# A change to a kernel

A Trainium2 kernel in raw Bass. Each change is traced through the code before it is run; then its result is given, and at the end why.

## The inputs

The reference program's inputs, by name, type and shape:

~~~text
L0_attn_x: float32 [2, 1024, 128]
L0_attn_W_q: float32 [128, 128]
L0_attn_W_k: float32 [128, 128]
L0_attn_W_v: float32 [128, 128]
L0_attn_W_o: float32 [128, 128]
L0_ffn_ln_gamma: float32 [128]
L0_ffn_ln_beta: float32 [128]
L0_ffn_fc1_q: int32 [128, 512]
L0_ffn_fc1_scales: float32 [1, 512]
L0_ffn_fc1_bias: float32 [512]
L0_ffn_fc2_q: int32 [512, 128]
L0_ffn_fc2_scales: float32 [4, 128]
L0_ffn_fc2_bias: float32 [128]
L1_attn_ln_gamma: float32 [128]
L1_attn_ln_beta: float32 [128]
L1_attn_Wq: float32 [128, 128]
L1_attn_bq: float32 [128]
L1_attn_Wk: float32 [128, 128]
L1_attn_bk: float32 [128]
L1_attn_Wv: float32 [128, 128]
L1_attn_bv: float32 [128]
L1_attn_Wo: float32 [128, 128]
L1_attn_bo: float32 [128]
L1_attn_mu: float32 [1, 1, 1, 1]
L1_ffn_w_gate: int32 [384, 128]
L1_ffn_w_up: int32 [384, 128]
L1_ffn_w_down: int32 [128, 384]
L2_attn_norm1_g: float32 [128]
L2_attn_norm1_b: float32 [128]
L2_attn_qkv_w: float32 [384, 128]
L2_attn_proj_w: float32 [128, 128]
L2_attn_proj_b: float32 [128]
L2_attn_norm2_g: float32 [128]
L2_attn_norm2_b: float32 [128]
L2_attn_fc1_w: float32 [512, 128]
L2_attn_fc1_b: float32 [512]
L2_attn_fc2_w: float32 [128, 512]
L2_attn_fc2_b: float32 [128]
L2_ffn_gate_w: float32 [16, 128]
L2_ffn_gate_bias: float32 [16]
L2_ffn_gate_proj: float32 [16, 176, 128]
L2_ffn_up_proj: float32 [16, 176, 128]
L2_ffn_down_proj: float32 [16, 128, 176]
L2_ffn_shared_gate_w: float32 [352, 128]
L2_ffn_shared_up_w: float32 [352, 128]
L2_ffn_shared_down_w: float32 [128, 352]
L3_attn_Wq: float32 [128, 128]
L3_attn_bq: float32 [128]
L3_attn_Wk: float32 [128, 128]
L3_attn_bk: float32 [128]
L3_attn_Wv: float32 [128, 128]
L3_attn_bv: float32 [128]
L3_attn_Wo: float32 [128, 128]
L3_attn_bo: float32 [128]
L3_ffn_Wr: float32 [128, 8]
L3_ffn_br: float32 [8]
L3_ffn_W1: float32 [8, 128, 512]
L3_ffn_b1: float32 [8, 512]
L3_ffn_W2: float32 [8, 512, 128]
L3_ffn_b2: float32 [8, 128]
~~~

## The kernel

This version passes the check below. Parts that the changes do not touch are left out, as marked.

~~~python
import concourse.bass as bass
from concourse import mybir
from contextlib import ExitStack
F32 = mybir.dt.float32
BF16 = mybir.dt.bfloat16
F32R = mybir.dt.float32r
I32 = mybir.dt.int32
ALU = mybir.AluOpType
ACT = mybir.ActivationFunctionType
AX = mybir.AxisListType
P = 128
D = 128
# ... lines 13 to 17 left out
NC = TOK // CH
# ... lines 19 to 24 left out
QH = S // CH
# ... lines 26 to 42 left out
E3, F3 = 8, 512
# ... lines 44 to 51 left out
def sandwich(nc, x, w, cols, rows, rope, fc1q, fc2q, s2row, l1int, l2fc, r2w, r2b, moe2,
             r3b, moe3a, moe3b, consts, out):
    ctx = ExitStack()
    with ctx:
# ... lines 56 to 62 left out
        with nc.sbuf_tensor("SHARED", [P, NARENA + TOK], F32) as shared:
            pass
        ROUNDED = [(a, b, sb(f"ROUNDED{a}", [P, b - a], F32R)) for a, b in zip(PIECES, PIECES[1:])]
# ... lines 66 to 97 left out
        def bank(i, a=0, b=CH):
            return PS[:, i * CH + a:i * CH + b]
# ... lines 100 to 114 left out
        def rounded(at, n):
            a, b, piece = [x for x in ROUNDED if x[0] <= at < x[1]][0]
            assert at + n <= b
            return piece[:, at - a:at - a + n]
# ... lines 119 to 154 left out
        y_ready = sem("y_ready")
# ... lines 156 to 168 left out
        class Edge:
            def __init__(self, name, slot=None, y=None, y_at=(4, 5, 6, 7), t_at=(0, 1, 0, 1), add=None,
                         inner=False, turn=True, eps2=None, keep=False, scale=1.0, bias=None, split=False,
                         pool_apply=()):
                self.name, self.slot, self.y, self.y_at, self.t_at = name, slot, y, y_at, t_at
                self.add, self.inner, self.turn, self.eps2, self.keep = add, inner, turn, eps2, keep
                self.scale, self.bias, self.split, self.pool_apply = scale, bias, split, pool_apply
                self.norm_y = slot is not None
            def stream(self):
                return XH if self.inner else X
            def count(self, c, counted):
                return sum(counted(edges[n]) for n, k in ORDER[:ORDER.index((self.name, c)) + 1])
            def n_y(self, c):
                return self.count(c, lambda e: e.norm_y)
            def n_x(self, c):
                return self.count(c, lambda e: e.turn)
            def n_keep(self, c):
                return self.count(c, lambda e: e.keep)
            def n_scale(self, c):
                return sum(edges[n].turn and k not in edges[n].pool_apply
                           for n, k in ORDER[:ORDER.index((self.name, c)) + 1])
            def y_tile(self, t):
                if self.add is not None:
                    return tile(XH, t)
                return bank(self.y_at[t // TPC], t % TPC * D, t % TPC * D + D)
            def wait_y(self, eng, c):
                eng.wait_ge(self.y, c + 1 if self.inner else self.n_y(c))
# ... lines 196 to 199 left out
        def four(c):
            return slice(c * TPC, c * TPC + TPC)
# ... lines 202 to 208 left out
        def dve_y(dve, own, e, c):
            e.wait_y(dve, c)
            if e.add is not None:
                own.wait()
                own.link(dve.scalar_tensor_tensor(out=chunk(XH, c), in0=bank(e.y_at[c]), scalar=e.add,
                                                  in1=chunk(XH, c), op0=ALU.mult, op1=ALU.add))
            dve_stats(dve, own, STY, MVY[:, e.slot], e.y_tile, c).then_inc(y_var, 1)
        def dve_x(dve, own, e, c):
# ... lines 217 to 223 left out
            elif e.inner:
                e.wait_y(dve, c)
                own.wait()
                own.link(dve.tensor_tensor(chunk(XH, c), chunk(XH, c), bank(e.y_at[c]), ALU.add))
# ... lines 228 to 244 left out
        def dve_edge(dve, own, e, before=lambda c: None):
# ... lines 246 to 259 left out
        def pool_x(own, e, c):
# ... lines 261 to 266 left out
            if c in e.pool_apply:
# ... lines 268 to 285 left out
        def act_apply(act, e, c):
            act.wait_ge(x_scale, e.n_scale(c))
            for t in tiles(c):
                ins = act.activation(tile(XN, t), tile(e.stream(), t), ACT.Identity, scale=RSX[:, t:t + 1],
                                     bias=NBX[:, t:t + 1])
            ins.then_inc(xn_ready, 1)
        def act_turned(act, e, c):
            act.wait_ge(xt_ready, e.n_x(c))
            src = bank(e.t_at[c])
            if e.split:
# ... lines 296 to 302 left out
        def act_edge(act, e):
            for s in range(NC + 1):
                if s < NC:
                    act_apply(act, e, s)
                if 0 <= s - 1 < NC:
                    act_turned(act, e, s - 1)
        def act_rolled(act, e, stage):
            act_apply(act, e, 0)
            for c in range(NC):
                act_turned(act, e, c)
                if c + 1 < NC:
                    act_apply(act, e, c + 1)
                stage(c)
        def pe_turn_x(pe, e, c):
            pe.wait_ge(xn_ready, e.n_x(c))
            for t in tiles(c):
                ins = pe.transpose(bank(e.t_at[c], t % TPC * D, t % TPC * D + D), tile(XN, t), ident[:, :])
# ... lines 320 to 326 left out
        A = {}
        def sems(L, names):
            for nm in names.split():
# ... lines 330 to 349 left out
        def pool_bias_rows(own):
            pool = own.eng
            pool.wait_ge(c_in, 48)
            for n, (src, rest, dst) in enumerate(((RWS, RW1, RW0), (RW1, RWS, RB[:, :]))):
# ... lines 354 to 383 left out
        def pe_qkv0(pe):
# ... lines 385 to 387 left out
            for c in range(NC):
# ... lines 389 to 396 left out
                for m, name in enumerate(("q0", "qs0", "k0", "ks0")):
# ... lines 398 to 404 left out
        def dve_rope(dve, L, i0, i1):
            for i in range(i0, i1):
                c, m = divmod(i, 2)
                pos = slice((c % QH) * CH, (c % QH) * CH + CH)
# ... lines 409 to 490 left out
        def sp_stack_second(sp, L):
            sp.wait_ge(A[L, "part2"], 2 * NC)
            for dst, parts in QK_ROWS:
                m = 0 if dst is qx else 1
                for t, part in enumerate(parts):
# ... lines 496 to 527 left out
        def pe_y(pe, t, pairs, bias, at=4 * CH, ready=None):
# ... lines 529 to 531 left out
            for n, (a, b) in enumerate(pairs):
                ins = pe.matmul(dst, a, b, start=bias is None and n == 0,
                                stop=n == len(pairs) - 1 and (bias is None or t % TPC == TPC - 1))
            if t % TPC == TPC - 1:
                ins.then_inc(ready or y_ready, 1)
        def act_attention_end(act, L, at, chunks=(2, 3)):
# ... lines 538 to 543 left out
        MAXES = [(0, 0), (6, 1), (2, 0), (7, 1), (6, 0), (5, 0), (5, 1), (4, 1), (4, 0), (7, 0), (3, 0), (1, 0)]
# ... lines 545 to 550 left out
        def max_cols(j):
            qt, hi = MAXES[j]
            return (qt + 1) * P - CH if hi else min(CH, (qt + 1) * P)
# ... lines 554 to 567 left out
        def pe_max(pe, slots, m):
            g, u = divmod(m, NMAX)
# ... lines 570 to 573 left out
            j, p = divmod(u, 2)
            qt, hi = MAXES[j]
            n = max_cols(j)
            diag = qt // TPC == hi
# ... lines 578 to 580 left out
            for x in range(2):
                r = slice(64 * x, 64 * x + ROWS)
                ins = pe.matmul(PS[:, slot(k, x):slot(k, x) + n], q[r, p, qt * P:qt * P + P],
                                key[r, p, hi * CH:hi * CH + n], start=True, stop=not diag)
            for half in range(2 if diag else 0):
                at = n - P + half * 64
                for x in range(2):
                    r = slice(64 * x, 64 * x + 64)
# ... lines 589 to 591 left out
        def dve_max(dve, slots, m):
            g, u = divmod(m, NMAX)
            if g >= NG:
                return
            j, p = divmod(u, 2)
            qt, hi = MAXES[j]
            k = slots.take()
            dve.wait_ge(A[0, "a_mm"], k + 1)
            dst = NMH[g % 2][:, 2 * p:2 * p + 2, qt - TPC:qt - TPC + 1] if hi else NM[g % 2][:, 2 * p:2 * p + 2, qt:qt + 1]
# ... lines 601 to 638 left out
        def pe_scores(pe, g, s, p):
# ... lines 640 to 642 left out
            for x in range(2):
                n = HG * (NSTEP * g + s) + 2 * p + x
                at = RING0[n % 3]
                r = slice(64 * x, 64 * x + ROWS + SHIFT0)
# ... lines 647 to 650 left out
                r = slice(64 * x, 64 * x + 64)
# ... lines 652 to 665 left out
        def pe_weighted(pe, t, part):
            g, s = divmod(t, NSTEP)
# ... lines 668 to 685 left out
        def act_out0(act, n):
            g, qh = divmod(n, QH)
# ... lines 688 to 709 left out
        def turn_due(m):
            g, u = divmod(m, NMAX)
# ... lines 712 to 730 left out
        def dve_beside_attend0(dve, own, g, s):
# ... lines 732 to 745 left out
            if g == 7 and s in (9, 10):
                c = s - 9
                dve.wait_ge(xt_ready, e.n_x(c))
                dve.tensor_scalar(chunk(hT, c), bank(e.t_at[c]), e.scale, e.bias, ALU.mult, ALU.add).then_inc(h_ready, 1)
# ... lines 750 to 844 left out
        NTH = {tile: v for v, tile in enumerate(SCORED)}
        GATES = [(n // 2, j) for n, j in SCORED if n % 2]
        SLOT = {tile: w for w, tile in enumerate(GATES)}
        def pe_tile(pe, n, j):
# ... lines 849 to 856 left out
            for f in range(a, b):
                kt, h = divmod(f, HG)
                r = slice(64 * (h % 2), 64 * (h % 2) + rows)
# ... lines 860 to 1067 left out
        MG = arena(3584, R2 * P)
        MU = arena(6784, R2 * P)
        MD = arena(9984, R2 * P)
        WB5 = [arena(13184 + CH * i, CH) for i in range(3)] + [arena(32256, CH)]
        M3A = arena(14784, E3 * F3)
        M3B = arena(18880, E3 * F3)
        WB7 = [arena(14208, CH), arena(32256, CH), arena(22976, CH)]
        SEM7 = (2, 3, 0)
        MGH, MUH = rounded(14784, R2 * P), rounded(14784 + R2 * P, R2 * P)
        MDH = rounded(0, R2 * P)
        MGL, MUL, MDL = [rounded(3584 + R2 * P * i, R2 * P) for i in range(3)]
        M3AH, M3BH = rounded(3584, E3 * F3), rounded(3584 + E3 * F3, E3 * F3)
        M3AL, M3BL = rounded(14784, E3 * F3), rounded(14784 + E3 * F3, E3 * F3)
# ... lines 1081 to 1093 left out
        def sp_late(sp):
# ... lines 1095 to 1103 left out
            for part, e0, e1 in ((3, 0, 2), (4, 2, 4), (5, 4, E3)):
                k = slice(e0 * F3, e1 * F3)
                gm = SHARED5 - (-e1 * F3 // P)
                um = SHARED5 - (-(18880 - 17984 + e1 * F3) // P)
                early.setdefault(min(gm, R2) if part < 5 else R2, []).append(("gm", part, M3A[:, k], moe3a[:, k]))
                early.setdefault(min(um, R2), []).append(("um", part, M3B[:, k], moe3b[:, k]))
# ... lines 1110 to 1143 left out
        def pe_ffn_unit(pe, n, w1, u):
            if u >= 2:
                pe.wait_ge(A[n, "f_act"], u - 1)
            c, m = divmod(u, 4)
            pe.matmul(bank(FB[n][u % 2]), w1[:, m * P:m * P + P], chunk(hT, c), start=True, stop=True)\
              .then_inc(A[n, "f_mm"], 1)
        def pe_ffn_down(pe, n, w2, hid, bias, c):
            pe.wait_ge(A[n, "f_act"], 4 * c + 4)
            for i in range(TPC):
                pe_y(pe, TPC * c + i, [(hid[c % 2][:, m, i * P:i * P + P], w2[:, m * D:m * D + D])
                                       for m in range(4)], bias)
        def act_ffn(act, n, c, hid, func, scale, bias):
            if c >= 2:
                act.wait_ge(y_ready, YB[n] + c - 1)
            for u in range(4 * c, 4 * c + 4):
                act_ffn_unit(act, n, u, hid, func, scale, bias)
        def act_ffn_unit(act, n, u, hid, func, scale, bias):
            c, m = divmod(u, 4)
# ... lines 1162 to 1174 left out
        def pe_glu_gate(pe, n):
            c, m = divmod(n, M3)
# ... lines 1177 to 1181 left out
        def pe_glu_up(pe, n):
            c, m = divmod(n, M3)
# ... lines 1184 to 1197 left out
        def dve_glu(dve, n):
            c, m = divmod(n, M3)
            dve.wait_ge(A[3, "sg"], n + 1)
            dve.wait_ge(A[3, "mm"], n + 1)
            if m == 0 and c >= 2:
                dve.wait_ge(y_ready, YB[3] + c - 1)
# ... lines 1204 to 1458 left out
        def act_first_between(act):
# ... lines 1460 to 1472 left out
            act_apply(act, e1, 2)
            act_turned(act, e1, 2)
            act_apply(act, e1, 3)
            act.wait_ge(y_ready, YB[1] + 1)
# ... lines 1477 to 1481 left out
            act_apply(act, e2, 0)
            act.wait_ge(y_ready, YB[1] + 2)
            silu(12)
            silu(13)
            act_apply(act, e2, 1)
# ... lines 1487 to 1504 left out
            act_apply(act, e2, 2)
# ... lines 1506 to 1510 left out
            act_apply(act, e2, 3)
            act_turned(act, e2, 3)
        def act_between(act):
# ... lines 1514 to 1524 left out
            act_apply(act, e3, 2)
# ... lines 1526 to 1528 left out
            act_apply(act, e3, 3)
# ... lines 1530 to 1532 left out
            act_apply(act, e4, 0)
# ... lines 1534 to 1536 left out
            act_apply(act, e4, 1)
# ... lines 1538 to 1544 left out
            act_apply(act, e4, 2)
            act_apply(act, e4, 3)
# ... lines 1547 to 1556 left out
            act_apply(act, e4b, 0)
            act_turned(act, e4b, 0)
            act_apply(act, e4b, 1)
# ... lines 1560 to 1566 left out
            act_apply(act, e4b, 2)
            gelu(4)
            act_apply(act, e4b, 3)
# ... lines 1570 to 1573 left out
            act.wait_ge(y_ready, YB[4] + 1)
            gelu(8)
            act_apply(act, e5, 0)
# ... lines 1577 to 1580 left out
            act.wait_ge(y_ready, YB[4] + 2)
# ... lines 1582 to 1584 left out
            act_apply(act, e5, 1)
# ... lines 1586 to 1741 left out
        def owners(r):
            k = ORDER5[r]
            cuts = [(e, max(k * P, e * I2), min(k * P + P, e * I2 + I2)) for e in range(E2)]
            return [(e, slice(a - k * P, z - k * P)) for e, a, z in cuts if a < z]
# ... lines 1746 to 1749 left out
        def sp_weights5(sp, c, r):
            n = weighted(R2 * c + r)
            slot = n % len(WB5)
            if n >= len(WB5):
                k, j = divmod(n - len(WB5), R2 - SHARED5)
# ... lines 1755 to 1758 left out
        def weights_landed5(c, r):
            n = weighted(R2 * c + r)
            done = [(k, j) for k in range(NC) for j in range(SHARED5, R2)][0:n + 1]
            return n % len(WB5), 16 * sum(len(owners(j)) for m, (k, j) in enumerate(done) if m % len(WB5) == n % len(WB5))
# ... lines 1763 to 1772 left out
        def dve_route5_a(dve, own, b):
            top1, top2, low, best, gs, gr = G5
            pair = CMP5[0].rearrange("p t g k -> p (t g k)")
            hi, lo = [pair[:, 64 * i:64 * i + 64].rearrange("p (n j) -> p n j", j=2) for i in range(2)]
# ... lines 1777 to 1781 left out
            dve.tensor_tensor(hi, v[:, :, 0:2], v[:, :, 2:4], ALU.max)
            own.link(dve.tensor_tensor(lo, v[:, :, 0:2], v[:, :, 2:4], ALU.min))
            dve.tensor_tensor(flat[0], hi[:, :, 0], hi[:, :, 1], ALU.max)
            dve.tensor_tensor(flat[1], hi[:, :, 0], hi[:, :, 1], ALU.min)
            own.link(dve.tensor_tensor(flat[2], lo[:, :, 0], lo[:, :, 1], ALU.max))
# ... lines 1787 to 1827 left out
        for nm in ("htl", "w", "w_own", "gm", "um", "sg", "t", "p", "hi", "h", "dm", "ot"):
# ... lines 1829 to 1837 left out
        def pool_split_weights(pool, stage, n, raw, hi, rest):
            pool.tensor_copy(hi, raw).then_inc(A[stage, "w_own"], 1)
            pool.wait_ge(A[stage, "w_own"], n + 1)
            pool.tensor_tensor(rest, raw, hi.bitcast(F32), ALU.subtract).then_inc(A[stage, "w"], 1)
# ... lines 1842 to 1846 left out
        W5 = {piece: n for n, piece in enumerate(SPLITS5)}
        def weighted(i):
            c, r = divmod(i, R2)
            return (R2 - SHARED5) * c + max(0, r - SHARED5)
        def pool_split5(pool, m, k):
            raw, hi, rest = dict(g=(MG, MGH, MGL), u=(MU, MUH, MUL), d=(MD, MDH, MDL))[m]
            at = slice(k * RP * P, (k + 1) * RP * P)
            pool_split_weights(pool, 5, W5[m, k], raw[:, at], hi[:, at], rest[:, at])
# ... lines 1855 to 1871 left out
        def pe_turn_y(pe, e, c, src, ready, n):
            pe.wait_ge(ready, n)
            for t in tiles(c):
                ins = pe.transpose(bank(e.y_at[c], t % TPC * D, t % TPC * D + D), tile(src, t), ident[:, :])
            ins.then_inc(y_ready, 1)
# ... lines 1877 to 1881 left out
        def gate5(eng, i):
            c, r = divmod(i, R2)
# ... lines 1884 to 1887 left out
        def pe_moe5(pe):
            def down(i):
                c, r = divmod(i, R2)
                pe.wait_ge(A[5, "hi"], i + 1)
# ... lines 1892 to 1897 left out
                k = slice(ORDER5[r] * D, ORDER5[r] * D + D)
                pe_hidden_parts(pe, bank(5), (MDH[:, k], MDL[:, k]), (HD5[i % LAG5], HL5[i % LAG5]),
                                r == 0, r == R2 - 1, A[5, "h"], i + 1).then_inc(A[5, "dm"], 1)
            def gate(i):
                c, r = divmod(i, R2)
                k = slice(ORDER5[r] * P, ORDER5[r] * P + P)
# ... lines 1904 to 1911 left out
            for i in range(N5):
                c, r = divmod(i, R2)
                x = (chunk(hR, c), chunk(HTL[5], c))
                k = slice(ORDER5[r] * P, ORDER5[r] * P + P)
# ... lines 1916 to 1973 left out
        def act_moe5(act):
            def upper(i):
# ... lines 1976 to 1978 left out
                act.activation(HD5[i % LAG5], up_bank5(i), ACT.Copy).then_inc(A[5, "hi"], 1)
# ... lines 1980 to 1990 left out
            for i in range(N5):
                c, r = divmod(i, R2)
# ... lines 1993 to 2001 left out
        def act_beside_moe5(act, c, r):
            if c == 0 and r == 0:
                act_turn_weights5(act, 0)
            if c == 0 and r == 3:
                act_apply(act, edges[5], 2)
            if c == 0 and r == 4:
                act_apply(act, edges[5], 3)
# ... lines 2009 to 2016 left out
            if c and r == (17 if c == 3 else 9):
                act_apply(act, edges[6], c - 1)
            if c and r == (21 if c == 3 else 12):
                act_turned(act, edges[6], c - 1)
            if c == 3 and r in (5, 6):
                act_apply(act, edges[7], r - 5)
# ... lines 2023 to 2038 left out
        def dve_moe5(dve, own):
            def rest(i):
                dve.wait_ge(A[5, "hi"], i + 1)
                dve.tensor_tensor(HL5[i % LAG5], up_bank5(i), HD5[i % LAG5].bitcast(F32), ALU.subtract)\
                   .then_inc(A[5, "h"], 1)
            for i in range(N5):
                c, r = divmod(i, R2)
# ... lines 2046 to 2055 left out
                c1, r1 = divmod(i + 1, R2)
                if i + 1 < N5 and r1 >= SHARED5 and not gate_on_pool5(c1, r1):
                    gate5(dve, i + 1)
                dve_beside_moe5(dve, own, c, r)
            rest(N5 - 1)
        def dve_beside_moe5(dve, own, c, r):
            if c == 0 and r == 0:
                dve_x(dve, own, edges[5], 2)
            if c == 0 and r == 1:
                dve_x(dve, own, edges[5], 3)
            if c == 0 and r == 12:
                dve_route5_a(dve, own, 1)
            if c == 0 and r == 15:
                dve_route5_b(dve, own, 1)
            if c == 0 and r == 18:
                dve_route5_c(dve, own, 1)
            if c == 0 and r == 21:
                dve_route5_d(dve, own, 1)
            if c and r == (12 if c == 3 else 5):
                dve_y(dve, own, edges[6], c - 1)
            if c and r == (14 if c == 3 else 6):
                dve_x(dve, own, edges[6], c - 1)
            if c in (1, 2) and r == 15:
                dve_lin_features(dve, c - 1, 0)
            if c in (1, 2) and r == 18:
                dve_lin_features(dve, c - 1, 1)
            if c == 2 and r == 20:
                dve_lin_kv(dve, 0)
            if c == 3 and r == 0:
                dve_y(dve, own, edges[7], 0)
            if c == 3 and r == 1:
                dve_y(dve, own, edges[7], 1)
            if c == 3 and r == 2:
                dve_x(dve, own, edges[7], 0)
            if c == 3 and r == 3:
                dve_x(dve, own, edges[7], 1)
            if c == 3 and r == 10:
                dve_logits7(dve, 0)
                dve_logits7(dve, 1)
            if c == 3 and r == 11:
                dve_route7_a(dve, own, 0)
            if c == 3 and r == 13:
                dve_route7_b(dve, own, 0)
            if c == 3 and r == 15:
                dve_route7_b2(dve, own, 0)
            if c == 3 and r == 17:
                dve_route7_c(dve, own, 0)
        def pool_moe5(pool, pw):
            for i in range(N5):
                c, r = divmod(i, R2)
                if gate_on_pool5(c, r):
                    if not gate_on_pool5(c, r - 1) and i > SHARED5:
                        pool.wait_ge(A[5, "t"], weighted(i))
                    gate5(pool, i)
                pool_beside_moe5(pw, c, r)
        def pool_beside_moe5(pw, c, r):
            if c and r == (13 if c == 3 else 6):
                pool_y(pw, edges[6], c - 1)
            if c and r == (15 if c == 3 else 7):
                pool_x(pw, edges[6], c - 1)
            if c == 3 and r in (1, 2):
                pool_y(pw, edges[7], r - 1)
            if c == 3 and r in (3, 4):
                pool_x(pw, edges[7], r - 3)
        def pool_from_moe5(pool, pw):
            pool.wait_ge(late_in[3], 16 * N_LATE[3])
            pool_split7(pool, 0)
            pool_rest_of_h(pool, 7, 0)
            pool_rest_of_h(pool, 7, 1)
            pool_split7(pool, 1)
            pool_y(pw, edges[6], 3)
            pool_x(pw, edges[6], 3)
            pool.wait_ge(late_in[4], 16 * N_LATE[4])
            pool_split7(pool, 2)
            pool_split7(pool, 3)
            pool.wait_ge(late_in[5], 16 * N_LATE[5])
            for e in range(4, E3):
                pool_split7(pool, e)
            for c in range(2, 4):
                pool_y(pw, edges[7], c)
            for c in range(2, 4):
# ... lines 2137 to 2148 stand in the diff
        RING7 = LAG7 + 1
        HM7 = (0, 1, 2, 5)
        GE7 = [spare[:, 512 * i:512 * i + 512] for i in range(4)] + [arena(2560, 512)]
        HG7 = [rounded(512 * i, 512) for i in range(RING7)]
        HL7 = [work_rounded(512 * i, 512) for i in (0, 1, 2, 3, 9)]
        YE7 = [work(2048 + 512 * i, 512) for i in range(2)]
        CA7 = work(3072, 512)
        CB7 = work(3584, 512)
        CC7 = work(4096, 512)
        ACC7 = arena(11776, TOK)
        M7 = E3 * 4
        N7 = M7 * NC
        def grid7(i, e):
            at = S + D + i * KT * E3
            return QSF[:, at:at + KT * e].rearrange("p (t e) -> p t e", e=e)
        SC7, SEL7, U7, V7, W7_, BEST7, MX7 = [grid7(i, E3) for i in range(6)] + [grid7(6, 2)]
        def pe_logits7(pe, c):
            pe.wait_ge(h_ready, edges[7].n_x(c))
            for t in tiles(c):
                at = t % TPC * E3
                ins = pe.matmul(bank(6 + c % QH, at, at + E3), tile(XH, t), R3W, start=True, stop=True)
            ins.then_inc(A[7, "lg"], 1)
        def dve_logits7(dve, c):
            dve.wait_ge(A[7, "lg"], c + 1)
            k = slice(c % QH * TPC, c % QH * TPC + TPC)
            dve.tensor_tensor(SC7[:, k], bank(6 + c % QH, 0, TPC * E3).rearrange("p (t e) -> p t e", e=E3),
                              R3B.unsqueeze(1).broadcast_to([P, TPC, E3]), ALU.add).then_inc(A[7, "lgs"], 1)
        def dve_route7_a(dve, own, b):
            dve.wait_ge(A[7, "lgs"], QH * b + QH)
            own.link(dve.tensor_reduce(out=MX7[:, :, 0:1], in_=SC7, axis=AX.X, op=ALU.max))
            dve.tensor_tensor(SC7, SC7, MX7[:, :, 0:1].broadcast_to([P, KT, E3]), ALU.subtract)\
               .then_inc(A[7, "sc"], 1)
        def dve_route7_b(dve, own, b):
            dve.wait_ge(A[7, "sc2"], 2 * b + 1)
            own.link(dve.tensor_reduce(out=MX7[:, :, 0:1], in_=SC7, axis=AX.X, op=ALU.add))
            own.link(dve.reciprocal(MX7[:, :, 1:2], MX7[:, :, 0:1]))
            own.link(dve.tensor_tensor(SC7, SC7, MX7[:, :, 1:2].broadcast_to([P, KT, E3]), ALU.mult))
            dve_top_k(dve, own, SC7, E3, 2, SEL7, BEST7, (U7, V7, W7_), KT)
        def dve_route7_b2(dve, own, b):
            dve_top_k_ties(dve, own, SC7, E3, 2, SEL7, BEST7, (U7, V7, W7_), KT)
            dve.tensor_tensor(SC7, SC7, BEST7[:, :, 0:1].broadcast_to([P, KT, E3]), ALU.subtract)\
               .then_inc(A[7, "sc"], 1)
        def dve_route7_c(dve, own, b):
            dve.wait_ge(A[7, "sc2"], 2 * b + 2)
            own.link(dve.tensor_tensor(SEL7, SEL7, SC7, ALU.mult))
            own.link(dve.tensor_reduce(out=MX7[:, :, 0:1], in_=SEL7, axis=AX.X, op=ALU.add))
            own.link(dve.reciprocal(MX7[:, :, 1:2], MX7[:, :, 0:1]))
            for h in range(QH):
                k = slice(h * TPC, h * TPC + TPC)
                ins = dve.tensor_tensor(CW7[b][:, :, h], SEL7[:, k], MX7[:, k, 1:2].broadcast_to([P, TPC, E3]), ALU.mult)
            ins.then_inc(A[7, "cw"], 1)
        def act_route7(act, b, i):
            flat = SC7.rearrange("p t e -> p (t e)")
            act.wait_ge(A[7, "sc"], 2 * b + i + 1)
            act.activation(flat, flat, ACT.Exp).then_inc(A[7, "sc2"], 1)
        def pe_turn_weights7(pe, b):
            pe.wait_ge(A[7, "cw"], b + 1)
            for k in range(TPC):
                ins = pe.transpose(bank(6, k * P, k * P + P)[0:QH * E3], CW7[b][:, k].rearrange("p h e -> p (h e)"),
                                   ident[:, :])
            ins.then_inc(A[7, "cwT"], 1)
        def act_turn_weights7(act, b):
            act.wait_ge(A[7, "cwT"], b + 1)
            if b:
                act.wait_ge(A[5, "wx"], 16 * (B + b))
            act.activation(WT7, bank(6)[0:QH * E3], ACT.Copy).then_inc(A[7, "cwTs"], 1)
        def sp_weights_out7(sp, b):
            sp.wait_ge(A[7, "cwTs"], b + 1)
            sp.dma_start(wx7[QH * E3 * b:QH * E3 * (b + 1)], WT7).then_inc(A[5, "wx"], 16)
            sp.wait_ge(A[5, "wx"], 16 * (B + b + 1))
        def sp_weights7(sp, n):
            slot = n % len(WB7)
            if n >= len(WB7):
                sp.wait_ge(A[7, "cc"], n - len(WB7) + 1)
            sp.dma_start(WB7[slot], wx7[n:n + 1].broadcast_to([P, CH])).then_inc(w5_in[SEM7[slot]], 16)
        def weights_landed7(n):
            slot = n % len(WB7)
            stage5 = [len(owners(j)) for k in range(NC) for j in range(SHARED5, R2)][SEM7[slot]::len(WB5)]
            return w5_in[SEM7[slot]], 16 * (sum(stage5) + n // len(WB7) + 1)
        def summed(n):
            c, e = divmod(n, E3)
            return (E3 - 1) * c + e
        def pe_moe7(pe):
            pe.wait_ge(A[7, "cwTs"], 1)
            pe_turn_y(pe, edges[6], 3, OT5, A[5, "ot"], NC)
# ... lines 2234 to 2255 stand in the diff
                    pe_parts(pe, bank(HM7[i % len(HM7)]), (M3AH[:, at], M3AL[:, at]), (chunk(hR, c), chunk(HTL[7], c)),
                             True, True).then_inc(A[7, "hm"], 1)
                if LAG7 <= i < N7 + LAG7:
                    second(i - LAG7)
                pe_beside_moe7(pe, c, m)
            pe_turn_y(pe, edges["end"], 3, ACC7, A[7, "acc"], summed(E3 * NC - 1))
        def pe_beside_moe7(pe, c, m):
            if c == 0 and m == 4:
                pe_lin_features(pe, 2, 0)
            if c == 0 and m == 9:
                pe_lin_features(pe, 2, 1)
            if c == 0 and m == 11:
                pe.wait_ge(A[6, "vf"], 5)
                pe_turn_x(pe, edges[6], 3)
            if c == 0 and m == 14:
                pe_lin_features(pe, 3, 0)
            if c == 0 and m == 18:
                pe_lin_features(pe, 3, 1)
            if c == 0 and m == 23:
                pe_lin_kv(pe, 1)
            if c == 0 and m == 26:
# ... lines 2277 to 2290 stand in the diff
                pe_turn_y(pe, edges["end"], 0, ACC7, A[7, "acc"], summed(E3 - 1))
            if c == 2 and m == 18:
                pe_turn_y(pe, edges["end"], 1, ACC7, A[7, "acc"], summed(2 * E3 - 1))
            if c == 3 and m == 14:
                pe.wait_ge(x_sum, edges["end"].n_y(0))
                pe_turn_y(pe, edges["end"], 2, ACC7, A[7, "acc"], summed(3 * E3 - 1))
        def act_moe7(act):
            for i in range(N7 + 5):
                c, m = divmod(i, M7)
# ... lines 2300 to 2308 stand in the diff
                        act.wait_ge(A[7, "w2"], n - RING7 + 1)
                    act.activation(HG7[n % RING7], GE7[n % RING7], ACT.Copy).then_inc(A[7, "hi"], 1)
                if i % 4 == 0 and 8 <= i:
                    n = (i - 8) // 4
                    act.wait_ge(A[7, "w2"], 4 * n + 4)
                    if n >= 2:
                        act.wait_ge(A[7, "cb"], n - 1)
                    act.activation(YE7[n % 2], bank(3 + n % 2), ACT.Identity, bias=col("eb2", n % E3))\
                       .then_inc(A[7, "ye"], 1)
                act_beside_moe7(act, c, m)
        def act_beside_moe7(act, c, m):
            if c == 0 and m == 5:
                act_lin_features(act, 2, 0)
            if c == 0 and m == 10:
                act_lin_features(act, 2, 1)
            if c == 0 and m == 12:
                act_turned(act, edges[6], 3)
            if c == 0 and m == 15:
                act_lin_features(act, 3, 0)
            if c == 0 and m == 19:
# ... lines 2329 to 2343 stand in the diff
            dve_x(dve, own, edges[6], 3)
            def station(n, k):
                c, e = divmod(n, E3)
                if k == 0:
                    dve.wait_ge(A[7, "ye"], n + 1)
                    if n:
                        dve.wait_ge(A[7, "cb"], n)
                    dve.tensor_scalar(CA7, YE7[n % 2], 0.0, None, ALU.max).then_inc(A[7, "ca"], 1)
                elif k == 1:
                    dve.wait_ge(A[7, "ca"], n + 1)
                    if n:
                        dve.wait_ge(A[7, "cc"], n)
                    dve.scalar_tensor_tensor(out=CB7, in0=YE7[n % 2], scalar=0.0, in1=CA7,
                                             op0=ALU.min, op1=ALU.add).then_inc(A[7, "cb"], 1)
                elif k == 2:
                    dve.wait_ge(A[7, "cb"], n + 1)
                    dve.wait_ge(*weights_landed7(n))
                    if n >= 2:
                        dve.wait_ge(A[7, "acc"], summed(n - 1))
                    dst = chunk(ACC7, c) if e == 0 else CC7
                    dve.tensor_tensor(dst, CB7, WB7[n % len(WB7)], ALU.mult).then_inc(A[7, "cc"], 1)
                elif e:
                    dve.wait_ge(A[7, "cc"], n + 1)
# ... lines 2367 to 2374 stand in the diff
                    dve.tensor_tensor(HL7[k], GE7[k], HG7[k].bitcast(F32), ALU.subtract).then_inc(A[7, "lo"], 1)
                if 9 <= i:
                    station((i - 9) // 4, (i - 9) % 4)
                dve_beside_moe7(dve, own, c, m)
            dve_end(dve, own, 3)
        def dve_end(dve, own, c):
            dve_y(dve, own, edges["end"], c)
            dve_x(dve, own, edges["end"], c)
            dve_shift(dve, own, c)
        def dve_beside_moe7(dve, own, c, m):
            if c == 0 and m == 7:
                dve_lin_features(dve, 2, 0)
            if c == 0 and m == 11:
                dve_lin_features(dve, 2, 1)
            if c == 0 and m == 16:
                dve_lin_features(dve, 3, 0)
            if c == 0 and m == 20:
                dve_lin_features(dve, 3, 1)
            if c == 0 and m == 24:
                dve_lin_kv(dve, 1)
            if c == 1 and m == 1:
                dve_y(dve, own, edges[7], 2)
                dve_y(dve, own, edges[7], 3)
            if c == 1 and m == 3:
# ... lines 2399 to 2414 stand in the diff
            if c == 2 and m == 18:
                dve_x(dve, own, edges["end"], 0)
                dve_shift(dve, own, 0)
            if c == 2 and m == 20:
                dve_y(dve, own, edges["end"], 1)
            if c == 2 and m == 22:
                dve_x(dve, own, edges["end"], 1)
                dve_shift(dve, own, 1)
            if c == 3 and m == 16:
                dve_y(dve, own, edges["end"], 2)
            if c == 3 and m == 18:
                dve_x(dve, own, edges["end"], 2)
                dve_shift(dve, own, 2)
        edges = {0: Edge(0, t_at=(0, 1, 2, 3)),
                 1: Edge(1, 0, y_ready, y_at=(1, 3, 6, 7), t_at=(1, 3, 0, 2), pool_apply=(0, 1), eps2=1, keep=True, scale=col("g0"), bias=col("b0")),
                 2: Edge(2, 1, y_ready, t_at=(0, 2, 0, 2), add=0.5, eps2=2, scale=col("g1"), bias=col("bb1")),
                 3: Edge(3, 2, y_ready, y_at=(7, 7, 6, 7), t_at=(7, 7, 0, 1), pool_apply=(0, 1)),
                 4: Edge(4, 3, y_ready, eps2=1, keep=True, scale=col("g2a"), bias=col("b2a")),
# ... lines 2433 to 2439 stand in the diff
        NBASE = 3
        block = ctx.enter_context(nc.Block())
        def dve_first_between(dve, own):
            e1, e2 = edges[1], edges[2]
            dve_y(dve, own, e1, 2)
            dve_x(dve, own, e1, 2)
            dve_y(dve, own, e1, 3)
            dve_x(dve, own, e1, 3)
            dve_keep(dve, own, e1, 2)
            dve_y(dve, own, e2, 0)
            dve_y(dve, own, e2, 1)
            dve_x(dve, own, e2, 0)
            dve_x(dve, own, e2, 1)
            dve_y(dve, own, e2, 2)
            dve_keep(dve, own, e1, 3)
            dve_x(dve, own, e2, 2)
            rest_of_part0(dve, 1, 0, (0,))
            rest_of_part0(dve, 1, 0, (1,))
            part2(dve, 1, 0, (0,))
            rest_of_part0(dve, 1, 1, (0,))
            part2(dve, 1, 0, (1,))
            rest_of_part0(dve, 1, 1, (1,))
            part2(dve, 1, 1, (0,))
            part2(dve, 1, 1, (1,))
            dve_y(dve, own, e2, 3)
            dve_x(dve, own, e2, 3)
        def dve_between(dve, own):
            e3, e4, e4b, e5 = edges[3], edges[4], edges["4b"], edges[5]
            last = QH * NG - 1
            dve.wait_ge(A[1, "mul"], NTILE * QH * NG)
            dve_glu(dve, 0)
            dve_out1_copy(dve, last)
            dve_glu(dve, 1)
            dve_out1_norm(dve, last)
            dve_glu(dve, 2)
            dve_y(dve, own, e3, 2)
            dve_glu(dve, 3)
            dve_x(dve, own, e3, 2)
            dve_y(dve, own, e3, 3)
            dve_glu(dve, 4)
            dve_y(dve, own, e4, 0)
            dve_glu(dve, 5)
            dve_x(dve, own, e3, 3)
            dve_glu(dve, 6)
            dve_x(dve, own, e4, 0)
            dve_glu(dve, 7)
            dve_y(dve, own, e4, 1)
            dve_glu(dve, 8)
            dve_glu(dve, 9)
            dve_x(dve, own, e4, 1)
            dve_glu(dve, 10)
            dve_y(dve, own, e4, 2)
            dve_glu(dve, 11)
            dve_keep(dve, own, e4, 0)
            dve_x(dve, own, e4, 2)
            dve_y(dve, own, e4, 3)
            dve.memset(VF[:, :, D:D + 1], 1.0)
            dve_feature(dve, own, 0, 0)
            dve_feature(dve, own, 0, 1)
            dve_feature(dve, own, 0, 2)
            dve_feature(dve, own, 1, 0)
            dve_feature(dve, own, 1, 1)
            dve_feature(dve, own, 1, 2)
            dve_x(dve, own, e4, 3)
            late(dve, 1)
            dve_kv_blocks(dve, 0)
            dve_linear_norm(dve, own, 0)
            dve_linear_norm(dve, own, 1)
            dve_linear_norm(dve, own, 2)
            dve_linear_norm(dve, own, 3)
            dve_keep(dve, own, e4, 1)
            dve_feature(dve, own, 2, 0)
            dve_feature(dve, own, 2, 1)
            dve_x(dve, own, e4b, 0)
            dve_feature(dve, own, 2, 2)
            dve_feature(dve, own, 3, 0)
            dve_feature(dve, own, 3, 1)
            dve_feature(dve, own, 3, 2)
            dve_x(dve, own, e4b, 1)
            dve_kv_blocks(dve, 1)
# ... lines 2520 to 2561 left out
        def pool_between(pool, pw):
# ... lines 2563 to 2605 left out
            for piece in SPLITS5[11:]:
                pool_split5(pool, *piece)
        @block.sync
        def _(sp):
            xv = x.rearrange("b (k p) d -> p (b k) d", p=P)
            Xv = X[:, :].rearrange("p (t d) -> p t d", d=D)
            for c in range(NC):
                k = slice(c * TPC, c * TPC + TPC)
# ... lines 2614 to 2626 left out
            for c in range(NC):
                k = slice(c * TPC, c * TPC + TPC)
# ... lines 2629 to 2723 left out
def layout(inputs):
# ... lines 2725 to 2765 left out
    s2row = np.broadcast_to(f["L0_ffn_fc2_scales"].reshape(1, -1), (P, F3))
# ... lines 2767 to 2779 left out
    moe3b = tiles(f["L3_ffn_W2"].reshape(E3 * F3, D))
# ... lines 2781 to 2785 left out
def kernel(**inputs):
# ... lines 2787 to 2800 left out
    for i, (shape, dtype) in enumerate(_OUTS):
# ... lines 2802 to 2806 left out
~~~

## The check

Each version is built for the chip and then run in the instruction-level simulator with its race detector on. The run must end, and the outputs must be finite and agree with the reference within bounds. A version can fail by a data race, a semaphore race, a deadlock, NaN or inf, wrong values, a read of memory that it has not written, or a refusal by the build. The simulator fills memory that was never written with NaN and refuses most reads of bytes that still belong to an earlier tile.

## Change 1, to the kernel above

~~~diff
--- before.py
+++ after.py
@@ -2137,12 +2137,29 @@
                 pool_x(pw, edges[7], c)
             for c in range(2, 4):
                 pool_rest_of_h(pool, 7, c)
+            for e in RAW7:
+                pool.wait_ge(A[7, "w2"], M7 + 4 * e + 4)
+                pool_split7_down(pool, e)
             for c in range(NC):
                 pool_y(pw, edges["end"], c)
+        RAW7 = (1, 2, 4, 5)
+        SPLITS7 = [(n, e) for e in range(E3) for n in range(2) if n == 0 or e not in RAW7] + [(1, e) for e in RAW7]
+        W7 = {piece: i for i, piece in enumerate(SPLITS7)}
+        def raw7(i):
+            c, m = divmod(i, M7)
+            return c < QH and m // 4 in RAW7
+        def hidden_split7(i):
+            return sum(not raw7(j) for j in range(i + 1))
+        def pool_split7_up(pool, e):
+            k = slice(e * F3, e * F3 + F3)
+            pool_split_weights(pool, 7, W7[0, e], M3A[:, k], M3AH[:, k], M3AL[:, k])
+        def pool_split7_down(pool, e):
+            k = slice(e * F3, e * F3 + F3)
+            pool_split_weights(pool, 7, W7[1, e], M3B[:, k], M3BH[:, k], M3BL[:, k])
         def pool_split7(pool, e):
-            k = slice(e * F3, e * F3 + F3)
-            pool_split_weights(pool, 7, 2 * e, M3A[:, k], M3AH[:, k], M3AL[:, k])
-            pool_split_weights(pool, 7, 2 * e + 1, M3B[:, k], M3BH[:, k], M3BL[:, k])
+            pool_split7_up(pool, e)
+            if e not in RAW7:
+                pool_split7_down(pool, e)
         for nm in ("hm", "ge", "hi", "lo", "w2", "ye", "ca", "cb", "cc", "acc", "lgs"):
             A[7, nm] = sem(f"S7_{nm}")
         LAG7 = 4
@@ -2234,22 +2251,27 @@
             def second(i):
                 n, k = divmod(i, 4)
                 m = i % M7
-                pe.wait_ge(A[7, "hi"], i + 1)
-                if k == 0:
-                    if n >= 2:
-                        pe.wait_ge(A[7, "ye"], n - 1)
-                    if n < E3:
-                        pe.wait_ge(A[7, "w"], 2 * n + 2)
+                e = n % E3
+                if k == 0 and n >= 2:
+                    pe.wait_ge(A[7, "ye"], n - 1)
                 at = slice(m * D, m * D + D)
+                if raw7(i):
+                    pe.wait_ge(A[7, "ge"], i + 1)
+                    pe.matmul(bank(3 + n % 2), M3B[:, at], GE7[i % RING7], start=k == 0, stop=k == 3)\
+                      .then_inc(A[7, "w2"], 1)
+                    return
+                pe.wait_ge(A[7, "hi"], hidden_split7(i))
+                if k == 0 and n // E3 == (QH if e in RAW7 else 0):
+                    pe.wait_ge(A[7, "w"], W7[1, e] + 1)
                 pe_hidden_parts(pe, bank(3 + n % 2), (M3BH[:, at], M3BL[:, at]), (HG7[i % RING7], HL7[i % RING7]),
-                                k == 0, k == 3, A[7, "lo"], i + 1).then_inc(A[7, "w2"], 1)
+                                k == 0, k == 3, A[7, "lo"], hidden_split7(i)).then_inc(A[7, "w2"], 1)
             for i in range(N7 + LAG7):
                 c, m = divmod(i, M7)
                 if i < N7:
                     if m == 0:
                         pe.wait_ge(A[7, "htl"], c + 1)
                     if c == 0 and m % 4 == 0:
-                        pe.wait_ge(A[7, "w"], m // 2 + 1)
+                        pe.wait_ge(A[7, "w"], W7[0, m // 4] + 1)
                     if i >= len(HM7):
                         pe.wait_ge(A[7, "ge"], i - len(HM7) + 1)
                     at = slice(m * P, m * P + P)
@@ -2277,14 +2299,14 @@
                 pe_lin_out(pe, 1)
             if c == 0 and m == 31:
                 pe_lin_proj(pe, 1)
-            if c == 1 and m == 11:
+            if c == 1 and m == 12:
                 pe_turn_x(pe, edges[7], 2)
-            if c == 1 and m == 12:
+            if c == 1 and m == 14:
                 pe_turn_x(pe, edges[7], 3)
-            if c == 1 and m == 16:
+            if c == 1 and m == 18:
                 pe_logits7(pe, 2)
                 pe_logits7(pe, 3)
-            if c == 1 and m == 30:
+            if c == 1 and m == 31:
                 pe_turn_weights7(pe, 1)
             if c == 2 and m == 14:
                 pe.wait_ge(A[7, "cwTs"], 2)
@@ -2300,9 +2322,12 @@
                 if i < N7:
                     act.wait_ge(A[7, "hm"], i + 1)
                     if i >= RING7:
-                        act.wait_ge(A[7, "lo"], i - RING7 + 1)
+                        if raw7(i - RING7):
+                            act.wait_ge(A[7, "w2"], i - RING7 + 1)
+                        else:
+                            act.wait_ge(A[7, "lo"], hidden_split7(i - RING7))
                     act.activation(GE7[i % RING7], bank(HM7[i % len(HM7)]), ACT.Gelu, bias=col("eb1", m)).then_inc(A[7, "ge"], 1)
-                if 1 <= i < N7 + 1:
+                if 1 <= i < N7 + 1 and not raw7(i - 1):
                     n = i - 1
                     act.wait_ge(A[7, "ge"], n + 1)
                     if n >= RING7:
@@ -2329,15 +2354,17 @@
                 act_lin_features(act, 3, 1)
             if c == 0 and m == 27:
                 act_lin_out(act, 1)
-            if c == 1 and m == 12:
+            if c == 1 and m in (9, 11):
+                act_apply(act, edges[7], 2 if m == 9 else 3)
+            if c == 1 and m == 13:
                 act_turned(act, edges[7], 2)
-            if c == 1 and m == 13:
+            if c == 1 and m == 15:
                 act_turned(act, edges[7], 3)
-            if c == 1 and m == 19:
+            if c == 1 and m == 21:
                 act_route7(act, 1, 0)
-            if c == 1 and m == 25:
+            if c == 1 and m == 26:
                 act_route7(act, 1, 1)
-            if c == 1 and m == 31:
+            if c == 2 and m == 0:
                 act_turn_weights7(act, 1)
         def dve_moe7(dve, own):
             dve_y(dve, own, edges[6], 3)
@@ -2367,8 +2394,8 @@
                     dve.tensor_tensor(chunk(ACC7, c), chunk(ACC7, c), CC7, ALU.add).then_inc(A[7, "acc"], 1)
             for i in range(N7 + 9):
                 c, m = divmod(i, M7)
-                if i < N7:
-                    dve.wait_ge(A[7, "hi"], i + 1)
+                if i < N7 and not raw7(i):
+                    dve.wait_ge(A[7, "hi"], hidden_split7(i))
                     if i >= RING7:
                         dve.wait_ge(A[7, "w2"], i - RING7 + 1)
                     k = i % RING7
@@ -2399,16 +2426,16 @@
                 dve_x(dve, own, edges[7], 2)
             if c == 1 and m == 5:
                 dve_x(dve, own, edges[7], 3)
-            if c == 1 and m == 17:
+            if c == 1 and m == 19:
                 dve_logits7(dve, 2)
                 dve_logits7(dve, 3)
-            if c == 1 and m == 18:
+            if c == 1 and m == 20:
                 dve_route7_a(dve, own, 1)
-            if c == 1 and m == 21:
+            if c == 1 and m == 23:
                 dve_route7_b(dve, own, 1)
-            if c == 1 and m == 23:
+            if c == 1 and m == 25:
                 dve_route7_b2(dve, own, 1)
-            if c == 1 and m == 27:
+            if c == 1 and m == 28:
                 dve_route7_c(dve, own, 1)
             if c == 2 and m == 16:
                 dve_y(dve, own, edges["end"], 0)
@@ -2433,7 +2460,7 @@
                  "4b": Edge("4b", None, A[4, "pj"], inner=True, scale=col("g2b"), bias=col("b2b")),
                  5: Edge(5, 4, y_ready, t_at=(0, 1, 6, 7), add=1.0, split=True),
                  6: Edge(6, 5, y_ready, y_at=(6, 6, 6, 6), t_at=(7, 7, 7, 7), pool_apply=(3,)),
-                 7: Edge(7, 6, y_ready, y_at=(6, 7, 6, 7), t_at=(6, 7, 6, 7), split=True, pool_apply=(2, 3)),
+                 7: Edge(7, 6, y_ready, y_at=(6, 7, 6, 7), t_at=(6, 7, 6, 7), split=True),
                  "end": Edge("end", 7, y_ready, y_at=(6, 7, 6, 7), turn=False)}
         def turned(n):
             return edges[n].n_x(NC - 1)
~~~

### Trace

1. Hunks in order.
- `pool_from_moe5`: four late down splits before the "end" `pool_y`. New `RAW7`, `SPLITS7`, `W7`, `raw7`, `hidden_split7`; split into up and down. Buffers M3A/M3B and their H/L parts; semaphores w, w_own, w2.
- `second`: raw experts multiply `M3B` by `GE7` directly; the rest wait on hi/lo by `hidden_split7`.
- PE main loop: w threshold becomes `W7[0, m // 4] + 1`.
- PE beside: turns of edge 7 at c=1 m=12, 14; logits at 18; weight turn at 31.
- ACT: GE7 reuse wait, hi skipped for raw units; edge 7 applies at m=9, 11; turned at 13, 15; route at 21, 26; weight turn at c=2 m=0.
- DVE: lo skipped for raw units; route steps at 19, 20, 23, 25, 28.
- Edge 7 loses `pool_apply=(2, 3)`.

2. Memory aliasing. `M3B = arena(18880, ...)` and `M3BL = ... rounded(14784 + E3 * F3, ...)` both start at 18880, span 4096. Hence the rest part lands on the raw weights if the two views share bytes, as the offsets suggest. Does Pool destroy raw weights that PE still needs? Raw use is c=0 and c=1 (`c < QH`; bank index `6 + c % QH` and `QH * b + QH` fit QH=2). For e=1 the last raw units are 36..39; Pool waits w2 >= 32+4+4 = 40, which is reached only when unit 39 completes. For e=5, units 52..55, wait 56. TensorE matmuls complete in program order, as the Trainium skill states in its TensorE page, so w2 counts units. No overwrite is early.

3. Is raw M3B loaded before PE reads it? At m=4, PE waits w >= W7[0,1]+1. SPLITS7 runs (0,0),(1,0),(0,1),(0,2),(0,3),(1,3),(0,4),(0,5),(0,6),(1,6),(0,7),(1,7),(1,1),(1,2),(1,4),(1,5). W7[0,1]=2, so the wait is 3. Pool increments that after `late_in[3]`, which covers experts 0 and 1 for both M3A and M3B. Experts 2 and 3 follow `late_in[4]`; 4..7 follow `late_in[5]`. The up wait in iteration 4e precedes `second(4e)` in iteration 4e+4. The transitive order holds.

4. Does Pool execute in SPLITS7 order? split7(0): up, down; split7(1): up only; 2: up; 3: up, down; 4, 5: up; 6, 7: both; then downs 1, 2, 4, 5. The order is identical, so w_own waits n+1 also match. PE at c=2 for raw e waits W7[1,e]+1 = 13..16; for the others it waits at c=0: e=0 needs 2, e=3 needs 6, e=6 needs 10, e=7 needs 12. c=3 reuses c=2's arrival.

5. Late M3BH writes at 7680+512e: the old code filled this same range earlier, and ACC7 starts at 11776. Splits 6 and 7 come sooner now because 4 and 5 do less. Could they hit stage 5's MDL (9984..13184)? Pool has already run `pool_y(pw, edges[6], 3)`, which follows OT5's last turn on PE and `dve_y`. Stage 5 is finished there.

6. Ring of five GE7 slots. Unit 9 reuses unit 4's slot: raw, so ACT waits w2 >= 5, the PE read of GE7[4]. Unit 5 reuses unit 0: nonraw, lo >= 1, DVE's read done. Unit 13 reuses unit 8 (e=2, raw): w2 >= 9. HG7 rewrite still waits `n - RING7 + 1` on w2, which every unit increments. HL7 likewise. For unit 12 hidden_split7(12) = 4+1 = 5; ACT has given hi for 0..3 and then 12, so it is the fifth. Last unit 127: 128-32 = 96 on all sides.

7. Accumulation: raw status depends on m//4, so all four k of an n share a path; `start=k == 0, stop=k == 3`. The ye wait precedes the raw return. The operands are F32 in SBUF, 128x128 and 128x512, into one bank: legal. The column slice `m * D` with m=4e+k is the same as for M3BH.

8. Deadlock with the raw waits. ACT unit i may wait w2 >= i-4, i.e. `second(i-5)` in PE iteration i-1; that raw unit needs ge i-4 and, at k == 0 with n >= 2, ye n-1, both of which ACT gave earlier. PE iteration i needs ge i-3. No cycle.

9. Edge 7 chunks 2, 3 now applied by ACT. Does x_scale arrive? `n_scale` recounts from `pool_apply`, and chunks 0 and 1 of the same edge already take this path. The left-out pool_x body holds the increment. ACT iteration 41 needs Pool's pool_x(2), thus DVE iterations 33 and 35; chunk 3 needs DVE 37. DVE 35 needs hi from ACT 36; 36 and 37 are raw and skip. Station at 37 is n=7 k=0, ye 8 from ACT 36. All are earlier than ACT 41.

10. xn_ready now mixes Pool's (6,3) and ACT's (7,2). ACT's follows x_scale, issued by Pool after its pool_x(6,3) in program order, and PE's edge 6 turn at c=0 m=11 precedes the projection that feeds (7,2). The counts cannot swap. The same chain orders rewriting XN after PE's earlier transposes.

11. Banks 6 and 7. Turn of chunk 2 into bank 6 at m=12 follows DVE's reads through x_scale and xn_ready. Logits at 18 wait h_ready, given after ACT's reads at 13, 15. The weight turn at 31 waits cw, after DVE read the logits. ACT reads bank 6 at c=2 m=0; PE waits `cwTs` 2 at c=2 m=14 before the "end" turns use it.

12. Route chain: PE 50 lg, DVE 51, 52 sc, ACT 53 sc2, DVE 55, 57 sc, ACT 58 sc2, DVE 60 cw, PE 63, ACT 64. DVE 57 needs hi of unit 57, given in ACT 58's main part before its beside part. DVE 60 needs hi from ACT 61, whose lo need is unit 56. PE 63 needs lo of unit 59, DVE 59. ACT 64 follows PE 63. Weights of n=16 are taken by DVE at iteration 75. No cycle appears.

13. Pool: `pool_rest_of_h(7, 2..3)` precedes the raw waits, so PE's htl waits at units 64 and 96 do not depend on w2 of later units. The last raw wait, w2 >= 56, precedes "end" chunk 0, which DVE begins at c=2 m=16.

14. Nothing fails in the printed lines. The riskiest access is the in-place down split over raw M3B, closed by `pool.wait_ge(A[7, "w2"], M7 + 4 * e + 4)`. Residual doubt lies in unseen pool_x and SP code. The forecast is a pass.

Verdict before the run: it passes the check (chance of passing: 84 in 100).

### Result

The version passed the check. It also gave the right result on a Trainium2 chip.

## Why change 1 passed

A near version read memory that it had not written, or went out of bounds:

~~~text
RuntimeError: Attempt to read data for sbuf tensor SHARED (id: 9) accessed memory that's potentially conflicting with
  - ROUNDED14784 (line 57, 
~~~

From that version to this one:

~~~diff
--- before.py
+++ after.py
@@ -2148,5 +2148,5 @@
         def raw7(i):
             c, m = divmod(i, M7)
-            return c < QH and m // 4 in RAW7 or i >= N7 - 4
+            return c < QH and m // 4 in RAW7
         def hidden_split7(i):
             return sum(not raw7(j) for j in range(i + 1))
~~~

The easiest place to break is the raw down weight. `M3B = arena(18880, E3 * F3)` and `M3BL`, whose offset is 14784 + 4096 = 18880, cover the same range, so `pool_split7_down` writes the rest over the raw expert.

A raw read by PE is therefore sound only before that expert's down split. `c < QH and m // 4 in RAW7` limits raw units to experts 1, 2, 4, 5 in chunks 0 and 1. `pool.wait_ge(A[7, "w2"], M7 + 4 * e + 4)` holds each of their splits back until the expert's last raw unit has completed: 40, 44, 52, 56. TensorE matmuls complete in program order (the Trainium skill, TensorE), so the count is enough.

The near version added `or i >= N7 - 4`, which made units 124 to 127 raw. They are expert 7 of chunk 3. Expert 7 is not in `RAW7`, so `pool_split7` had already split its down weight, and PE's unit 28 had waited for that with w >= 12. `pe.matmul(..., M3B[:, at], GE7[i % RING7], ...)` then reads columns 22464 to 22976 through SHARED after ROUNDED14784 took them. The message names those two tensors; the pair `M3B` and `M3BL` is likely. The rule comes from the code's offsets and the check's refusal of bytes now held by another tile.

The trace in hindsight. The forecast was right. Step 2 decided it: the in-place split over raw `M3B` and the w2 thresholds 40 and 56. Step 4 supplies the other half, that experts 0, 3, 6, 7 are split early and read split from chunk 0 on.

Recounted: `W7` positions, 96 split units, the ring waits, and the route chain from 50 to 64 all agree.

Step 2 took the sharing of bytes from equal offsets; the near version's message supports it. Steps 9 and 10 rested on the left-out body of `pool_x` and on the unprinted link from the projection to edge 7. The pass settles both for the simulator, and the chip gave the right result.

To carry over. When some units read a raw buffer that a later split overwrites in place, check for every unit the predicate selects, the last ones included, that its expert's split is held until that read has completed.
